# A change to a kernel

A Trainium2 kernel in raw Bass. Each change is traced through the code before it is run; then its result is given, and at the end why.

## The inputs

From the reference program:

~~~python
kernel_name = 'mk_gnn_preln_d1_gnn_r8_b86b4c'
_drawn_inputs = setup_inputs
def setup_inputs(seed: int=0):
    np.random.seed(seed)
    _w = jnp.asarray
    def _rec_inputs():
        import jax
        import jax.numpy as jnp
        _gk = jax.random.key(seed)
        x = -0.000202 + 1 * jax.random.normal(jax.random.fold_in(_gk, 1), (12500, 64), jnp.float32)
        src = jax.random.randint(jax.random.fold_in(_gk, 2), (400000,), 0, 12500, jnp.int32)
        dst = jax.random.randint(jax.random.fold_in(_gk, 3), (400000,), 0, 12500, jnp.int32)
        _o = jnp.argsort(dst, stable=True)
        src = src[_o]
        dst = dst[_o]
        return (x, src, dst)
    x, src, dst = _rec_inputs()
    def _L0_gnn_setup():
        import jax, jax.numpy as jnp
        import numpy as np
        N = 12500
        E = 150000
        D = 64
        L = 3
        key = jax.random.key(seed)
        ks = jax.random.split(key, 8)
        s = 1.0 / np.float32(np.sqrt(D))
        x = jax.random.normal(ks[0], (N, D), jnp.float32)
        edge_index = jax.random.randint(ks[1], (2, E), 0, N, dtype=jnp.int32)
        W1 = jax.random.normal(ks[2], (L, D, D), jnp.float32) * s
        b1 = jnp.zeros((L, D), jnp.float32)
        W2 = jax.random.normal(ks[3], (L, D, D), jnp.float32) * s
        b2 = jnp.zeros((L, D), jnp.float32)
        Wf = jax.random.normal(ks[4], (D, D), jnp.float32) * s
        bf = jnp.zeros((D,), jnp.float32)
        return {'x': x, 'edge_index': edge_index, 'W1': W1, 'b1': b1, 'W2': W2, 'b2': b2, 'Wf': Wf, 'bf': bf}
    _L0_gnn_all = _L0_gnn_setup()
    _L0_gnn_in = {k: v for k, v in _L0_gnn_all.items() if k in ('W1', 'b1', 'W2', 'b2', 'Wf', 'bf')}
    del _L0_gnn_all
    return {'x': x, 'src': src, 'dst': dst, 'L0_gnn_W1': _L0_gnn_in['W1'], 'L0_gnn_b1': _L0_gnn_in['b1'], 'L0_gnn_W2': _L0_gnn_in['W2'], 'L0_gnn_b2': _L0_gnn_in['b2'], 'L0_gnn_Wf': _L0_gnn_in['Wf'], 'L0_gnn_bf': _L0_gnn_in['bf']}
def setup_inputs(seed=0):
    import zlib
    import numpy as np
    out = dict(_drawn_inputs(seed))
    spreads = {'L0_gnn_b1': (0.0, 0.1), 'L0_gnn_b2': (0.0, 0.1), 'L0_gnn_bf': (0.0, 2.0)}
    factors = {'x': 119.276}
    for name, (base, spread) in spreads.items():
        noise = np.random.default_rng([zlib.crc32(name.encode()), seed]).standard_normal(out[name].shape)
        drawn = base * np.exp(spread * noise) if base else spread * noise
        out[name] = jnp.asarray(drawn.astype(out[name].dtype))
    for name, factor in factors.items():
        out[name] = (out[name] * factor).astype(out[name].dtype)
    return out
~~~

## The kernel

This version passes the check below. Parts that the changes do not touch are left out, as marked.

~~~python
from contextlib import ExitStack
import numpy as np
import concourse.bass as bass
# ... lines 4 to 10 stand in the diff
P = 128
N, D, L, E = 12500, 64, 3, 400000
KT = -(-N // P)
# ... lines 14 to 21 stand in the diff
GRAN = 16
ROWS = E // GRAN
FAN = 32
TOP = -(-ROWS // FAN)
LAST_START = ROWS - WIN // GRAN
# ... lines 27 to 34 stand in the diff
ROUND = 12582912.0
BIG = 1 << 24
BATCH = 2
BKEYS = BATCH * TRIO
# ... lines 39 to 53 stand in the diff
LN_SUM_TO_MEAN = 1.0 / D
def gnn_kernel(nc, x, src, dst, W1, b1, W2, b2, Wf, bf, out):
    ctx = ExitStack()
    with ctx:
        def sb(name, shape, dt):
            return ctx.enter_context(nc.sbuf_tensor(name, shape, dt))
# ... lines 60 to 66 left out
        h0_dram = scratch("h0_dram", (NP, D), F32)
        h_dram = scratch("h_dram", (NP, D), F32)
# ... lines 69 to 75 stand in the diff
        W1s = sb("W1s", [P, L, D], F32)
        W2s = sb("W2s", [D, L, D], F32)
        Wfs = sb("Wfs", [D, D], F32)
        b1s = sb("b1s", [D, L], F32)
        b2s = sb("b2s", [D, L], F32)
        b2row = sb("b2row", [P, L, D], F32)
        bfrow = sb("bfrow", [P, D], F32)
# ... lines 83 to 88 stand in the diff
        node_hi = sb("node_hi", [P, WT], F32)
        cnt = sb("cnt", [P, WT], F32)
        row = sb("row", [P, WT], F32)
        row_i = sb("row_i", [P, WT], I32)
        start_i = sb("start_i", [P, WT], I32)
# ... lines 94 to 107 stand in the diff
            if len(shape) == 2:
                v = v.rearrange("p (a b) -> p a b", a=shape[0])
            if len(shape) == 3:
                v = v.rearrange("p (a b c) -> p a b c", a=shape[0], b=shape[1])
            return v, at + n
        dst_t, at = view(0, [PC], I32, PK)
        src_t, at = view(at, [PC], I32, PK)
        pa, at = view(at, [PC], F32, PK)
        pb, at = view(at, [PC], F32, PK)
        pc, at = view(at, [PC], I32, PK)
        firsts, at = view(at, [ROWS // PK], I32, PK)
        first_i, at = view(at, [TOP], I32, 1)
        first_f, at = view(at, [TOP], F32, 1)
        keys, at = view(0, [4 * WT, KEYS], F16)
        win, end = view(at, [WT, WIN], I32)
        win_row, end = view(end, [WT, WIN], I32)
        win_rowf = win_row.bitcast(F32)
# ... lines 125 to 140 stand in the diff
        V, at = view(at, [SBC], F32, D)
        x_t, at = view(at, [SBT, D], F32)
        out_t, at = view(at, [SBT, D], F32)
        tile_h, at = view(0, [D], F32)
        tile_agg, at = view(at, [D], F32)
        tile_x, at = view(at, [D], F32)
        tile_z, at = view(at, [D], F32)
        tile_hn, at = view(at, [D], F32)
        tile_m, at = view(at, [D], F32)
        zT_g, at = view(at, [P], F32, D)
        uT_g, at = view(at, [P], F32, D)
        hT_g, at = view(at, [P], F32, D)
        vT_g, at = view(at, [P], F32, D)
        e_dst, at = view(at, [1], I32)
        e_src, at = view(at, [1], I32)
        e_to, at = view(at, [1], I32)
        e_srcf, at = view(at, [1], F32)
        e_seen, at = view(at, [1], F32)
        e_msg, at = view(at, [D], F32)
        e_agg, at = view(at, [D], F32)
        e_diag, at = view(at, [P], F32)
# ... lines 162 to 182 stand in the diff
        es = [{n: sem(f"edges_{n}_{l}") for n in (
            "dst_loaded", "src_loaded", "messages", "sums", "vector", "tensor", "added")} for l in range(L)]
        counts_loaded = [sem(f"counts_loaded_{r}") for r in range(RING)]
        counts_stored = [s["counts_stored_0"], s["counts_stored_1"]]
        chain = [0]
        def link(ins, eng):
            chain[0] += 1
            ins.then_inc(s["vector_chain"], 1)
            eng.wait_ge(s["vector_chain"], chain[0])
        passed = {e: sem(f"waits_passed_{e}") for e in ("sync", "scalar", "tensor", "gpsimd")}
        def wait_alone(eng, semaphore, value):
            eng.wait_ge(semaphore, value)
            if not isinstance(value, int):
                eng.sem_inc(passed[{"SP": "sync", "Activation": "scalar", "PE": "tensor", "Pool": "gpsimd"}[eng.engine.name]], 1)
# ... lines 197 to 199 left out
        EDGE_CHUNKS = E // P
        def tiles_before(kind, l, t):
            each = TILE_SIGNALS[kind]
            return t * each[l + 1] + KT * sum(each[:l + 1])
        def general(eng, tile, edges):
            eng.wait_ge(s["verdict"], 2)
            fine = eng.value_load(good_i[0:1, 0:1], min_val=0, max_val=1)
            with eng.If(fine < 1):
                for l in range(-1, L):
                    if tile is not None:
                        with eng.Fori(0, KT - 1) as i:
# ... lines 211 to 216 left out
        def _(sp):
# ... lines 218 to 238 left out
            sp.wait_ge(s["h0_made"], 1)
# ... lines 240 to 268 stand in the diff
                    if l == L - 1:
                        load_x(i)
# ... lines 271 to 288 stand in the diff
                n = TAIL if isinstance(i, int) else P
                sp.dma_start(tile_h, (h0_dram if l <= 0 else h_dram)[rows, :]).then_inc(gs["loaded"], 16)
                if l >= 0:
                    sp.dma_start(tile_agg, agg_dram[rows, :]).then_inc(gs["loaded"], 16)
# ... lines 293 to 315 left out
        def _(pool):
            nc.gpsimd.memset(msg[:, KT - 1, :], 0.0).then_inc(s["x_padded"], 1)
            pool.wait_ge(s["x_padded"], 1)
            pool.dma_start(msg[:, 0:KT - 1, :], x[0:(KT - 1) * P, :].rearrange("(k p) d -> p k d", p=P)).then_inc(
# ... lines 320 to 336 stand in the diff
            pool.wait_ge(s["firsts_stored"], 32)
            for t in range(WT):
# ... lines 339 to 347 left out
            pool.wait_ge(s["h0_kept"], -(-KT // 4))
            pool.wait_ge(s["keys_kept"], WT)
# ... lines 350 to 356 stand in the diff
                            [P, KEYS, 2])).then_inc(s["keys_copied"], 1)
                if not first:
                    pool.wait_ge(s["hidden0_done"], i)
                nc.gpsimd.tensor_copy(hS[:], hT[0:D, ds(i * 2 * P, 2 * P)]).then_inc(s["h_copied"], 1)
# ... lines 361 to 363 left out
            for l in range(L):
                pool.wait_ge(s["peak_made"], l + 1)
                nc.gpsimd.partition_all_reduce(scal[:, l, 1:2], scal[:, l, 0:1], P, bass.bass_isa.ReduceOp.max).then_inc(
                    s["peak_shared"], 1)
                if l == L - 1:
# ... lines 369 to 375 stand in the diff
            def edges(l):
# ... lines 377 to 391 left out
        def _(dve):
            v = nc.vector
            dve.wait_ge(s["dst_loaded"], 16)
            v.tensor_copy(firsts, dst_t.rearrange("p (c g) -> p c g", g=GRAN)[:, :, 0]).then_inc(s["firsts_made"], 1)
            dve.wait_ge(s["src_loaded"], 16)
# ... lines 397 to 408 stand in the diff
            v.tensor_copy(first_f, first_i).then_inc(s["tops_cast"], 1)
# ... lines 410 to 443 left out
            v.tensor_scalar(start_i[:], row[:], float(LAST_START), None, ALU.min).then_inc(s["starts_found"], 1)
            dve.wait_ge(s["windows_gathered"], 16 * WT)
            link(v.tensor_scalar(win_row, win, LO_BITS, None, ALU.arith_shift_right), dve)
            link(v.tensor_scalar(win, win, (1 << LO_BITS) - 1, None, ALU.bitwise_and), dve)
# ... lines 448 to 462 stand in the diff
                    last = v.tensor_copy(trio[OVER:P, :, :, 2], over[OVER:P, :, :, 1])
                last.then_inc(s["keys_kept"], 1)
            dve.wait_ge(s["keys_kept"], WT)
            def hot_tile(i, first):
                def compare_keys(out, width, key):
                    v_shape = [P, BKEYS, width // 2, 2]
                    return v.tensor_tensor(
# ... lines 470 to 490 stand in the diff
            dve.wait_ge(s["h0_stored"], 16)
# ... lines 492 to 502 stand in the diff
                v.tensor_reduce(c[0], peak[:, 0:peaks], AX.X, ALU.max).then_inc(s["peak_made"], 1)
                dve.wait_ge(s["peak_shared"], l + 1)
# ... lines 505 to 508 left out
                v.tensor_scalar(c[5], c[4], 2.0 ** 14, None, ALU.mult).then_inc(s["scale_made"], 1)
                for n in range(SPLIT):
                    t = slice(n * SBT, (n + 1) * SBT)
# ... lines 512 to 561 stand in the diff
            v.tensor_tensor(good_i[:], good[0:1, 2:3], good[0:1, 3:4], ALU.mult).then_inc(s["verdict"], 1)
            def tile(l, i):
                if l == -1 and isinstance(i, int):
                    v.memset(msg[:], 0.0).then_inc(gs["zeros_made"], 1)
# ... lines 566 to 603 left out
        def _(act):
# ... lines 605 to 607 left out
            for n in range(-(-KT // 4)):
                w = min(4, KT - 4 * n) * P
                act.wait_ge(s["h0_turned"], n + 1)
                last = a.copy(hT[0:D, n * 4 * P:n * 4 * P + w], ps[0:D, 2 + n % 2, 0:w])
# ... lines 612 to 626 stand in the diff
                        a.activation(uS[:], ps[0:D, 6, 0:2 * P], ACT.Relu, bias=b1s[:, 0:1]).then_inc(
                            s["hidden0_kept"], 1)
            keep_tile(0, True)
            with act.Fori(1, BUILD) as i:
                keep_tile(i, False)
            def epilogue(l, i):
                g = i + l * SB
                for b in range(SBB):
                    act.wait_ge(s["u_done"], g * SBB + b + 1)
                    a.activation(U[:, b * NB:(b + 1) * NB], ps[0:D, 4 + b % 2, 0:NB], ACT.Relu,
                                 bias=b1s[:, l:l + 1]).then_inc(s["u_kept"], 1)
# ... lines 638 to 646 stand in the diff
                    act.wait_ge(s["v_done"], g * SBB + b + 1)
                    a.activation(V[:, b * NB:(b + 1) * NB], ps[0:D, 4 + b % 2, 0:NB], ACT.Relu,
                                 bias=b1s[:, l + 1:l + 2]).then_inc(s["v_kept"], 1)
# ... lines 650 to 660 left out
            def tile(l, i):
# ... lines 662 to 670 left out
                if l < L - 1:
                    act.wait_ge(gs["tensor"], pe_before + (2 if l == -1 else 5))
                    a.activation(vT_g, ps[0:D, 4, 0:P], relu, bias=b1s[:, l + 1:l + 2]).then_inc(gs["scalar"], 1)
            general(act, tile, None)
# ... lines 675 to 681 stand in the diff
                last = t.matmul(ps[:, j, 0:half], ones[0:1, :], first_f[:, j * half:(j + 1) * half], start=True, stop=True)
            last.then_inc(s["tops_spread"], 1)
            pe.wait_ge(s["h0_made"], 1)
            for n in range(-(-KT // 4)):
# ... lines 686 to 689 left out
                last.then_inc(s["h0_turned"], 1)
            pe.wait_ge(s["keys_made"], 1)
            for n in range(WT):
# ... lines 693 to 699 stand in the diff
            pe.wait_ge(s["weights_loaded"], 16 * 8)
# ... lines 701 to 729 stand in the diff
                        for k in range(2):
                            last = t.matmul(ps[:, 7, k * D:(k + 1) * D], uS[:, k * P:(k + 1) * P], W2s[:, 0, :],
                                            start=True, stop=True)
                        last.then_inc(s["message0_done"], 1)
            multiply_tile(0, True)
            with pe.Fori(1, BUILD) as i:
                multiply_tile(i, False)
            def mlp_stage(l, i, n):
# ... lines 738 to 761 left out
                else:
# ... lines 763 to 769 left out
                    for k in range(7):
                        c = (7 * w + k) * P
                        last = t.matmul(ps[:, 6 + w, k * D:(k + 1) * D], frm[:, c:c + P], weights, start=True, stop=True)
                    last.then_inc(s["m_done"], 1)
# ... lines 774 to 789 stand in the diff
                    if c < CH - 1:
                        last.then_inc(s["counts_used"], 1)
# ... lines 792 to 843 left out
~~~

## The check

Each version is built for the chip and then run in the instruction-level simulator with its race detector on. The run must end, and the outputs must be finite and agree with the reference within bounds. A version can fail by a data race, a semaphore race, a deadlock, NaN or inf, wrong values, a read of memory that it has not written, or a refusal by the build. The simulator fills memory that was never written with NaN and refuses most reads of bytes that still belong to an earlier tile.

## Change 1, to the kernel above

~~~diff
--- before.py
+++ after.py
@@ -4,7 +4,7 @@
 from concourse import mybir
 from concourse.alu_op_type import AluOpType as ALU
 F32, F16, F8 = mybir.dt.float32, mybir.dt.float16, mybir.dt.float8e4
-I32, U8 = mybir.dt.int32, mybir.dt.uint8
+I32, U16, U8 = mybir.dt.int32, mybir.dt.uint16, mybir.dt.uint8
 ACT = mybir.ActivationFunctionType
 AX = mybir.AxisListType
 ds = bass.ds
@@ -14,8 +14,10 @@
 NP = KT * P
 TAIL = N - (KT - 1) * P
 GN = 4
+HALF = NP // 2
+HALF_T = KT // 2
 HI = P // GN
-LO = NP // HI
+LO = HALF // HI
 TG = P // GN
 MAIN, OVER = 128, 64
 WIN = MAIN + OVER
@@ -27,8 +29,10 @@
 WT = -(-KT * TG // P)
 PAIRS = TG // 2
 TRIO = 3
-KEYS = 2 * PAIRS * TRIO
-COUNT_UNIT = 16.0
+KINDS = 3
+KEYS = KINDS * PAIRS * TRIO
+NIBBLE = 16
+COUNT_UNIT = 2.0 ** -9
 LO_BITS = 9
 PK = 100
 PC = E // PK
@@ -39,15 +43,20 @@
 HOTS = 4
 PSLOTS = 3
 BUILD = KT // 2
-IPAIRS = 2 * PAIRS
+TB = PAIRS // BATCH
+IB = 2 * TB
+MESSAGES = 2 * P
+HIST = 3 * P
 NB = 448
 SBB = 4
 SBC = NB * SBB
+SBH = SBC // 2
 SBT = SBC // P
 SB = NP // SBC
 CK = 7
 CH = KT // CK
 RING = 4
+WIDE = 2
 SLOT_LOADS = [len(range(s, CH, RING)) for s in range(RING)]
 SPLIT = SB
 EPS = 1e-5
@@ -69,7 +78,7 @@
         m_dram = scratch("m_dram", (NP, D), F32)
         agg_dram = scratch("agg_dram", (NP, D), F32)
         counts_rows = counts_dram.rearrange("k g p n -> (k g p n)").rearrange(
-            "(c k r s) -> c r k s", k=CK, r=P, s=NP)
+            "(c k r s) -> c r k s", k=CK, r=P, s=HALF)
         hT = sb("hT", [P, NP], F32)
         msg = sb("msg", [P, KT, D], F32)
         parts = sb("parts", [P, KT, P], F16)
@@ -83,6 +92,7 @@
         ident = sb("ident", [P, P], F32)
         ident16 = sb("ident16", [P, P], F16)
         ones = sb("ones", [P, P], F32)
+        ones16 = sb("ones16", [P, 2], F16)
         iota = sb("iota", [P, LO], F16)
         node_i = sb("node_i", [P, WT], I32)
         node = sb("node", [P, WT], F32)
@@ -94,14 +104,14 @@
         stat = sb("stat", [P, 4, KT], F32)
         peak = sb("peak", [P, BUILD], F32)
         scal = sb("scal", [P, L, 8], F32)
-        finite = sb("finite", [P, SBB * SB], F32)
+        found = sb("found", [P, 2, BUILD], F32)
         good = sb("good", [P, 4], F32)
         good_i = sb("good_i", [1, 1], I32)
         pad_i = sb("pad_i", [1, TOP * FAN - ROWS], I32)
         ARENA = 95232
         arena = sb("arena", [P, ARENA], U8)
         def view(at, shape, dt, rows=P):
-            size = {F32: 4, I32: 4, F16: 2, F8: 1}[dt]
+            size = {F32: 4, I32: 4, F16: 2, U8: 1}[dt]
             n = size * int(np.prod(shape))
             assert at % 4 == 0 and at + n <= ARENA
             v = arena[0:rows, at:at + n].bitcast(dt)
@@ -125,16 +135,19 @@
         fan, end = view(end, [WT, FAN], I32)
         fan_f, _ = view(at, [WT, FAN], F32)
         compare, _ = view(at, [TOP], F32)
-        col_key, end = view(ARENA - 4 * WT * 2 * P, [WT, 2 * P], F16)
+        col_key, end = view(ARENA - 2 * KINDS * WT * 2 * P, [WT, 2 * P], F16)
         row_key, end = view(end, [WT, 2 * P], F16)
+        weight, end = view(end, [WT, 2 * P], F16)
+        assert end <= ARENA
         hot_c, at = view(at, [HOTS, BKEYS, LO], F16)
         hot_r, at = view(at, [HOTS, BKEYS, P], F16)
-        stage, at = view(at, [2 * TG, LO], F8)
-        assert at <= ARENA - 2 * WT * 2 * P
+        hot_w, at = view(at, [HOTS, BKEYS, P], F16)
+        stage, at = view(at, [2 * TG, LO], U8)
         key_now = sb("key_now", [P, 2, KEYS, 2], F16)
         hS = sb("hS", [D, 2 * P], F32)
         uS = sb("uS", [D, 2 * P], F32)
-        ring, at = view(0, [RING, CK * SBC], F8)
+        ring, at = view(0, [RING, CK * SBH], U8)
+        spread, at = view(at, [WIDE, 2, CK * SBH], U8)
         zP, at = view(at, [SBC], F32)
         U, at = view(at, [SBC], F32, D)
         hN, at = view(at, [SBC], F32, D)
@@ -162,21 +175,19 @@
         e_same, at = view(at, [P], F32)
         e_before, at = view(at, [P], F32)
         below, at = view(at, [P], F32)
-        in_key, _ = view(0, [WT, WIN], F32)
-        zero_zP = sb("zero_zP", [P, NB], F32)
         ps = ctx.enter_context(nc.psum_tensor("ps", [P, 8, 512], F32))
         s = {n: sem(n) for n in (
             "dst_loaded", "src_loaded", "x_loaded", "weights_loaded", "constants_made", "pad_made", "x_padded",
             "firsts_made", "firsts_stored", "tops_loaded", "tops_cast", "tops_spread",
             "packed_made", "packed_stored", "rows_found", "fans_gathered", "starts_found", "windows_gathered",
             "vector_chain", "variance_made", "root_made", "h0_made", "h0_stored", "h0_turned", "h0_kept", "h_zeroed",
-            "keys_made", "keys_turned", "keys_kept", "keys_copied", "hots_made", "pair_multiplied", "pair_kept",
+            "keys_made", "keys_turned", "keys_kept", "keys_copied", "rows_made", "hots_made", "batch_multiplied", "batch_kept", "found_kept",
             "counts_stored_0", "counts_stored_1",
             "h_copied", "hidden0_done", "hidden0_kept", "message0_done", "message_kept",
-            "peak_found", "finite_found", "peak_made", "peak_shared", "scale_made", "upper_made", "parts_made",
-            "counts_used", "sums_done", "sums_read", "u_done", "u_kept", "h_done", "h_kept", "h_saved",
+            "peak_found", "peak_made", "peak_shared", "scale_made", "upper_made", "parts_made",
+            "counts_unpacked", "counts_used", "sums_done", "sums_read", "u_done", "u_kept", "h_done", "h_kept", "h_saved",
             "v_done", "v_kept", "m_done", "m_kept", "x_again", "out_done", "out_made", "out_read", "out_stored",
-            "zeros_made", "good_made", "good_shared", "verdict",
+            "good_made", "good_shared", "verdict",
         )}
         gs = {n: sem("general_" + n) for n in (
             "tensor", "scalar", "vector", "loaded", "stored", "zeros_made", "agg_cleared", "below_made")}
@@ -240,29 +251,27 @@
             sp.dma_start(h0_dram.rearrange("(k p) d -> p k d", p=P), msg[:]).then_inc(s["h0_stored"], 16)
             with sp.Fori(0, BUILD) as i:
                 for u in range(2):
-                    wait_alone(sp, s["pair_kept"], i * IPAIRS + (u + 1) * PAIRS)
+                    wait_alone(sp, s["batch_kept"], i * IB + (u + 1) * TB)
                     sp.dma_start(counts_dram[ds(i * 2 + u, 1)].rearrange("k g p n -> p (k g) n"),
-                                 stage[:, u * TG:(u + 1) * TG, :].bitcast(U8)).then_inc(counts_stored[u], 16)
+                                 stage[:, u * TG:(u + 1) * TG, :]).then_inc(counts_stored[u], 16)
             sp.wait_ge(counts_stored[0], 16 * BUILD)
             sp.wait_ge(counts_stored[1], 16 * BUILD)
-            sp.wait_ge(s["verdict"], 1)
             def load_stretch(sbase, l, first):
                 g = sbase + l * SB
                 for c in range(CH):
                     r = c % RING
                     if c >= RING:
-                        wait_alone(sp, s["counts_used"], g * (CH - 1) + (c - RING + 1))
+                        wait_alone(sp, s["counts_unpacked"], g * CH + (c - RING + 1))
                     elif not first:
                         before = max(k for k in range(CH) if k % RING == r)
-                        if before == CH - 1:
-                            wait_alone(sp, s["sums_done"], g * SBB)
-                        else:
-                            wait_alone(sp, s["counts_used"], g * (CH - 1) + (before + 1 - (CH - 1)))
-                    sp.dma_start(ring[:, r, :].rearrange("p (k n) -> p k n", k=CK).bitcast(U8),
-                                 counts_rows[c][:, :, ds(sbase * SBC, SBC)]).then_inc(counts_loaded[r], 16)
+                        wait_alone(sp, s["counts_unpacked"], g * CH + (before + 1 - CH))
+                    sp.dma_start(ring[:, r, :].rearrange("p (k n) -> p k n", k=CK),
+                                 counts_rows[c][:, :, ds(sbase * SBH, SBH)]).then_inc(counts_loaded[r], 16)
             def load_x(sbase):
-                sp.dma_start(x_t, x[ds((sbase - 1) * SBC, SBC), :].rearrange("(k p) d -> p k d", p=P)).then_inc(
-                    s["x_again"], 16)
+                for w in range(2):
+                    sp.dma_start(x_t[:, 7 * w:7 * w + 7, :],
+                                 x[ds((sbase - 1) * SBH + w * HALF, SBH), :].rearrange("(k p) d -> p k d", p=P)).then_inc(
+                        s["x_again"], 16)
             for l in range(L):
                 load_stretch(0, l, l == 0)
                 with sp.Fori(1, SB) as i:
@@ -271,18 +280,22 @@
                     load_stretch(i, l, False)
                     if l == L - 1:
                         wait_alone(sp, s["out_made"], 2 * i)
-                        sp.dma_start(out[ds((i - 1) * SBC, SBC), :].rearrange("(k p) d -> p k d", p=P), out_t).then_inc(
-                            s["out_stored"], 16)
+                        for w in range(2):
+                            sp.dma_start(out[ds((i - 1) * SBH + w * HALF, SBH), :].rearrange("(k p) d -> p k d", p=P),
+                                         out_t[:, 7 * w:7 * w + 7, :]).then_inc(s["out_stored"], 16)
             sp.wait_ge(s["out_made"], 2 * (SB - 1))
-            last = (SB - 1) * SBC
-            sp.dma_start(x_t[:, 0:SBT - 1, :], x[last:last + (SBT - 1) * P, :].rearrange("(k p) d -> p k d", p=P)).then_inc(
-                s["x_again"], 16)
-            sp.dma_start(x_t[0:TAIL, SBT - 1, :], x[last + (SBT - 1) * P:N, :]).then_inc(s["x_again"], 16)
+            last = (SB - 1) * SBH
+            pieces = [(slice(0, 7), last, P), (slice(7, SBT - 1), last + HALF, P), (slice(SBT - 1, SBT), (KT - 1) * P, TAIL)]
+            for t, at, n in pieces:
+                rows = (t.stop - t.start - 1) * P + n
+                sp.dma_start(x_t[0:n, t, :], x[at:at + rows, :].rearrange("(k p) d -> p k d", p=n)).then_inc(
+                    s["x_again"], 16)
             sp.wait_ge(s["out_made"], 2 * SB)
-            sp.dma_start(out[last:last + (SBT - 1) * P, :].rearrange("(k p) d -> p k d", p=P),
-                         out_t[:, 0:SBT - 1, :]).then_inc(s["out_stored"], 16)
-            sp.dma_start(out[last + (SBT - 1) * P:N, :], out_t[0:TAIL, SBT - 1, :]).then_inc(s["out_stored"], 16)
-            sp.wait_ge(s["out_stored"], 16 * (SB + 1))
+            for t, at, n in pieces:
+                rows = (t.stop - t.start - 1) * P + n
+                sp.dma_start(out[at:at + rows, :].rearrange("(k p) d -> p k d", p=n), out_t[0:n, t, :]).then_inc(
+                    s["out_stored"], 16)
+            sp.wait_ge(s["out_stored"], 16 * (2 * (SB - 1) + 3))
             sp.wait_ge(s["h0_stored"], 16)
             def tile(l, i):
                 rows = ds(i * P, P)
@@ -320,17 +333,18 @@
                 s["x_loaded"], 16)
             pool.dma_start(msg[0:TAIL, KT - 1, :], x[(KT - 1) * P:N, :]).then_inc(s["x_loaded"], 16)
             nc.gpsimd.memset(pad_i[:], BIG).then_inc(s["pad_made"], 1)
+            nc.gpsimd.memset(ones16[:], 1.0).then_inc(s["constants_made"], 1)
             nc.gpsimd.memset(ones[:], 1.0).then_inc(s["constants_made"], 1)
             nc.gpsimd.iota(iota[:], pattern=[[1, LO]], base=0, channel_multiplier=0,
                            allow_small_or_imprecise_dtypes=True).then_inc(s["constants_made"], 1)
             nc.gpsimd.iota(node_i[:], pattern=[[GN * P, WT]], base=0, channel_multiplier=GN).then_inc(
                 s["constants_made"], 1)
-            pool.wait_ge(s["constants_made"], 3)
+            pool.wait_ge(s["constants_made"], 4)
             nc.gpsimd.affine_select(out=ident[:], in_=ones[:], compare_op=ALU.is_equal, fill=0.0, base=0,
                                     pattern=[[-1, P]], channel_multiplier=1).then_inc(s["constants_made"], 1)
-            pool.wait_ge(s["constants_made"], 4)
+            pool.wait_ge(s["constants_made"], 5)
             nc.gpsimd.tensor_copy(ident16[:], ident[:]).then_inc(s["constants_made"], 1)
-            pool.wait_ge(s["constants_made"], 5)
+            pool.wait_ge(s["constants_made"], 6)
             nc.gpsimd.memset(hT[D:P, :], 0.0).then_inc(s["h_zeroed"], 1)
             pool.wait_ge(s["h_zeroed"], 1)
             pool.wait_ge(s["rows_found"], 1)
@@ -350,7 +364,7 @@
             def copy_h(i, first):
                 for u in range(2):
                     if not first:
-                        pool.wait_ge(s["hots_made"], (i * 2 + u - 1) * (PAIRS // BATCH))
+                        pool.wait_ge(s["hots_made"], (i * 2 + u - 1) * TB)
                     nc.gpsimd.tensor_copy(
                         key_now[:, u, :, :],
                         keys[:, ds(i * 2 + u, 1), :].rearrange("p a k -> p (a k)").unsqueeze(2).to_broadcast(
@@ -369,7 +383,9 @@
                     break
                 with pool.Fori(0, SB) as i:
                     pool.wait_ge(s["h_kept"], (i + l * SB) * SBB + SBB)
-                    nc.gpsimd.tensor_copy(hT[0:D, ds(i * SBC, SBC)], hN).then_inc(s["h_saved"], 1)
+                    for w in range(2):
+                        nc.gpsimd.tensor_copy(hT[0:D, ds(i * SBH + w * HALF, SBH)], hN[:, w * SBH:(w + 1) * SBH]).then_inc(
+                            s["h_saved"], 1)
             pool.wait_ge(s["good_made"], 1)
             nc.gpsimd.partition_all_reduce(good[:, 2:4], good[:, 0:2], P, bass.bass_isa.ReduceOp.add).then_inc(
                 s["good_shared"], 1)
@@ -397,12 +413,12 @@
             link(v.tensor_scalar(pa, src_t, 1.0 / LO, -0.5 + 1.0 / 1024, ALU.mult, ALU.add), dve)
             link(v.tensor_scalar(pb, pa, ROUND, ROUND, ALU.add, ALU.subtract), dve)
             link(v.scalar_tensor_tensor(pc, pb, -float(LO), src_t, ALU.mult, ALU.add), dve)
-            link(v.scalar_tensor_tensor(src_t, dst_t, float(HI), pb, ALU.mult, ALU.add), dve)
-            v.tensor_scalar(dst_t, src_t, LO_BITS, None, ALU.logical_shift_left).then_inc(s["vector_chain"], 1)
-            chain[0] += 1
-            dve.wait_ge(s["vector_chain"], chain[0])
+            link(v.tensor_scalar(pa, src_t, float(HALF), HI - 0.5, ALU.is_ge, ALU.mult), dve)
+            link(v.tensor_tensor(pb, pb, pa, ALU.subtract), dve)
+            link(v.scalar_tensor_tensor(pa, dst_t, float(HI), pb, ALU.mult, ALU.add), dve)
+            link(v.tensor_scalar(dst_t, pa, float(1 << LO_BITS), None, ALU.mult), dve)
             v.tensor_tensor(pc, dst_t, pc, ALU.bitwise_or).then_inc(s["packed_made"], 1)
-            dve.wait_ge(s["constants_made"], 3)
+            dve.wait_ge(s["constants_made"], 4)
             link(v.tensor_copy(node[:], node_i[:]), dve)
             link(v.tensor_scalar(node_hi[:], node[:], float(HI), None, ALU.mult), dve)
             dve.wait_ge(s["tops_loaded"], 16)
@@ -448,15 +464,19 @@
             link(v.tensor_tensor(win_rowf, win_row, node_hi[:].unsqueeze(2).to_broadcast([P, WT, WIN]),
                                  ALU.subtract), dve)
             link(v.tensor_scalar(row_key[:, :, 0:WIN], win_rowf, float(P), -1.0, ALU.min, ALU.max), dve)
+            link(v.tensor_scalar(win_rowf, win, float(1 << (LO_BITS - 1)), NIBBLE - 1.0, ALU.is_ge, ALU.mult), dve)
+            link(v.tensor_scalar(weight[:, :, 0:WIN], win_rowf, 1.0, None, ALU.add), dve)
+            link(v.tensor_scalar(win, win, (1 << (LO_BITS - 1)) - 1, None, ALU.bitwise_and), dve)
             link(v.tensor_copy(col_key[:, :, 0:WIN], win), dve)
-            link(v.tensor_copy(row_key[:, :, WIN:2 * P], row_key[:, :, MAIN:WIN]), dve)
+            for key in (row_key, weight):
+                link(v.tensor_copy(key[:, :, WIN:2 * P], key[:, :, MAIN:WIN]), dve)
             v.tensor_copy(col_key[:, :, WIN:2 * P], col_key[:, :, MAIN:WIN]).then_inc(s["keys_made"], 1)
             for t in range(WT):
                 dve.wait_ge(s["keys_turned"], t + 1)
                 bank = ps[:, 4 + t % 4, :].bitcast(F16).rearrange("p (a g) -> p a g", a=8)
                 to = keys[:, 4 * t:4 * t + 4, :]
-                for j in range(2):
-                    trio = to[:, :, j * (KEYS // 2):(j + 1) * (KEYS // 2)].rearrange("p k (g n) -> p k g n", n=TRIO)
+                for j in range(KINDS):
+                    trio = to[:, :, j * PAIRS * TRIO:(j + 1) * PAIRS * TRIO].rearrange("p k (g n) -> p k g n", n=TRIO)
                     v.tensor_copy(trio[:, :, :, 0:2], bank[:, 2 * j, :].rearrange("p (k g two) -> p k g two", k=4, two=2))
                     over = bank[:, 2 * j + 1, :].rearrange("p (k g two) -> p k g two", k=4, two=2)
                     v.tensor_copy(trio[0:OVER, :, :, 2], over[0:OVER, :, :, 0])
@@ -470,33 +490,45 @@
                         out.rearrange("p c (m two) -> p c m two", two=2),
                         iota[:, 0:width].rearrange("p (m two) -> p m two", two=2).unsqueeze(1).to_broadcast(v_shape),
                         key.unsqueeze(2).to_broadcast(v_shape), ALU.is_equal)
-                for q in range(0, IPAIRS, BATCH):
-                    u, slot = q // PAIRS, q // BATCH % HOTS
-                    if q % PAIRS == 0:
+                v_shape = [P, BKEYS, P // 2, 2]
+                for q in range(IB):
+                    u, slot = q // TB, q % HOTS
+                    if q % TB == 0:
                         dve.wait_ge(s["keys_copied"], i * 2 + u + 1)
-                    if not first or q >= HOTS * BATCH:
-                        dve.wait_ge(s["pair_multiplied"], i * IPAIRS + q - (HOTS - 1) * BATCH)
-                    k = q % PAIRS * TRIO
-                    compare_keys(hot_r[:, slot, :, :], P, key_now[:, u, k:k + BKEYS, :])
-                    k += KEYS // 2
-                    compare_keys(hot_c[:, slot, :, :], LO, key_now[:, u, k:k + BKEYS, :]).then_inc(s["hots_made"], 1)
-                    if q == 16:
+                    if not first or q >= HOTS:
+                        dve.wait_ge(s["batch_multiplied"], i * IB + q - HOTS + 1)
+                    k = [(n * TB + q % TB) * BKEYS for n in range(KINDS)]
+                    compare_keys(hot_r[:, slot, :, :], P, key_now[:, u, k[0]:k[0] + BKEYS, :]).then_inc(s["rows_made"], 1)
+                    compare_keys(hot_c[:, slot, :, :], LO, key_now[:, u, k[1]:k[1] + BKEYS, :])
+                    dve.wait_ge(s["rows_made"], i * IB + q + 1)
+                    v.tensor_tensor(hot_w[:, slot, :, :].rearrange("p c (m two) -> p c m two", two=2),
+                                    hot_r[:, slot, :, :].rearrange("p c (m two) -> p c m two", two=2),
+                                    key_now[:, u, k[2]:k[2] + BKEYS, :].unsqueeze(2).to_broadcast(v_shape),
+                                    ALU.mult).then_inc(s["hots_made"], 1)
+                    if q == 1 and not first:
+                        count_found(i - 1)
+                    if q == 8:
                         dve.wait_ge(s["message0_done"], i + 1)
-                        v.tensor_tensor(msg[:, ds(i * 2, 2), :], ps[:, 7, 0:2 * D].rearrange("p (k d) -> p k d", k=2),
+                        v.tensor_tensor(msg[:, ds(i * 2, 2), :], ps[:, 7, MESSAGES:MESSAGES + 2 * D].rearrange("p (k d) -> p k d", k=2),
                                         b2row[:, 0:1, :].to_broadcast([P, 2, D]), ALU.add).then_inc(s["message_kept"], 1)
-                    if q == 18:
+                    if q == 9:
                         dve.wait_ge(s["message_kept"], i + 1)
                         v.tensor_reduce(peak[:, ds(i, 1)], msg[:, ds(i * 2, 2), :].rearrange("p k d -> p (k d)"), AX.X,
                                         ALU.max, apply_absolute_value=True).then_inc(s["peak_found"], 1)
+            def count_found(i):
+                dve.wait_ge(s["batch_multiplied"], (i + 1) * IB)
+                rows = ps[:, 6:8, HIST:HIST + TG]
+                v.tensor_reduce(found[:, 0, ds(i, 1)], rows, AX.XY, ALU.add)
+                v.tensor_reduce(found[:, 1, ds(i, 1)], rows, AX.XY, ALU.max).then_inc(s["found_kept"], 1)
             dve.wait_ge(s["h0_stored"], 16)
             hot_tile(0, True)
             with dve.Fori(1, BUILD) as i:
                 hot_tile(i, False)
-            dve.wait_ge(counts_stored[0], 16 * BUILD)
-            dve.wait_ge(counts_stored[1], 16 * BUILD)
-            link(v.tensor_scalar(in_key, row_key[:, :, 0:WIN], 0.0, None, ALU.is_ge), dve)
-            link(v.scalar_tensor_tensor(in_key, row_key[:, :, 0:WIN], P - 1.0, in_key, ALU.is_le, ALU.mult), dve)
-            v.tensor_reduce(good[:, 0:1], in_key, AX.XY, ALU.add).then_inc(s["verdict"], 1)
+            count_found(BUILD - 1)
+            dve.wait_ge(s["found_kept"], BUILD)
+            v.tensor_reduce(good[:, 0:1], found[:, 0, :], AX.X, ALU.add)
+            link(v.tensor_reduce(good[:, 1:2], found[:, 1, :], AX.X, ALU.max), dve)
+            v.tensor_scalar(good[:, 1:2], good[:, 1:2], NIBBLE - 1.0, None, ALU.is_le).then_inc(s["good_made"], 1)
             def scale_and_split(l, peaks):
                 c = [scal[:, l, j:j + 1] for j in range(8)]
                 dve.wait_ge(s["peak_found"], BUILD + l * 2 * SB)
@@ -512,50 +544,69 @@
                     dve.wait_ge(s["upper_made"], l * SPLIT + n + 1)
                     v.scalar_tensor_tensor(parts[:, t, D:P], msg[:, t, :], c[5], parts[:, t, 0:D], ALU.mult,
                                            ALU.subtract).then_inc(s["parts_made"], 1)
-            def epilogue(l, i):
+            def unpack(sbase, l, c, after):
+                g = sbase + l * SB + after
+                dve.wait_ge(counts_loaded[c % RING], (g * SLOT_LOADS[c % RING] + c // RING + 1) * 16)
+                if c >= WIDE:
+                    dve.wait_ge(s["counts_used"], g * (CH - 1) + c - WIDE + 1)
+                elif not (isinstance(g, int) and g == 0):
+                    if c == WIDE - 1:
+                        dve.wait_ge(s["sums_done"], g * SBB)
+                    else:
+                        dve.wait_ge(s["counts_used"], g * (CH - 1))
+                packed = ring[:, c % RING, :].bitcast(U16)
+                v.tensor_scalar(spread[:, c % WIDE, 0, :].bitcast(U16), packed, 0x0F0F, None, ALU.bitwise_and)
+                v.tensor_scalar(spread[:, c % WIDE, 1, :].bitcast(U16), packed, 4, 0x0F0F, ALU.logical_shift_right,
+                                ALU.bitwise_and).then_inc(s["counts_unpacked"], 1)
+            def read_sums(l, i):
                 g = i + l * SB
                 for b in range(SBB):
                     dve.wait_ge(s["sums_done"], g * SBB + b + 1)
                     if l and b == 0:
-                        dve.wait_ge(s["h_saved"], l * SB)
+                        dve.wait_ge(s["h_saved"], 2 * l * SB)
                     cols = slice(b * NB, (b + 1) * NB)
                     v.scalar_tensor_tensor(zP[:, cols], ps[:, b, 0:NB], scal[:, l, 6:7],
-                                           hT[:, ds(i * SBC + b * NB, NB)], ALU.mult, ALU.add).then_inc(s["sums_read"], 1)
-                    if l == 0:
-                        dve.wait_ge(s["sums_read"], g * SBB + b + 1)
-                        v.tensor_scalar(zero_zP[:], zP[:, cols], 0.0, None, ALU.mult).then_inc(s["zeros_made"], 1)
-                        dve.wait_ge(s["zeros_made"], g * SBB + b + 1)
-                        v.tensor_reduce(finite[:, ds(i * SBB + b, 1)], zero_zP[:], AX.X, ALU.add).then_inc(
-                            s["finite_found"], 1)
-                for w in range(2):
-                    bank = ps[:, 6 + w, 0:7 * D].rearrange("p (k d) -> p k d", d=D)
-                    dve.wait_ge(s["m_done"], g * 2 + w + 1)
-                    if l < L - 1:
-                        t = ds(i * SBT + 7 * w, 7)
-                        v.tensor_tensor(msg[:, t, :], bank, b2row[:, l + 1:l + 2, :].to_broadcast([P, 7, D]),
-                                        ALU.add).then_inc(s["m_kept"], 1)
-                        dve.wait_ge(s["m_kept"], g * 2 + w + 1)
-                        v.tensor_reduce(peak[:, ds(i * 2 + w, 1)], msg[:, t, :].rearrange("p k d -> p (k d)"), AX.X,
-                                        ALU.max, apply_absolute_value=True).then_inc(s["peak_found"], 1)
-                    else:
-                        t = slice(7 * w, 7 * w + 7)
-                        if w == 0 and not (isinstance(i, int) and i == 0):
-                            dve.wait_ge(s["out_stored"], 16 * i)
-                        v.tensor_tensor(out_t[:, t, :], bank, bfrow[:].unsqueeze(1).to_broadcast([P, 7, D]),
-                                        ALU.add).then_inc(s["m_kept"], 1)
-                        dve.wait_ge(s["m_kept"], g * 2 + w + 1)
-                        dve.wait_ge(s["x_again"], 16 * i + (32 if isinstance(i, int) and i == SB - 1 else 16))
-                        v.tensor_tensor(out_t[:, t, :], out_t[:, t, :], x_t[:, t, :], ALU.add).then_inc(s["out_made"], 1)
+                                           hT[:, ds(i * SBH + b // 2 * HALF + b % 2 * NB, NB)], ALU.mult,
+                                           ALU.add).then_inc(s["sums_read"], 1)
+            def finish(l, i, w):
+                g = i + l * SB
+                bank = ps[:, 6 + w, 0:7 * D].rearrange("p (k d) -> p k d", d=D)
+                dve.wait_ge(s["m_done"], g * 2 + w + 1)
+                if l < L - 1:
+                    t = ds(i * 7 + w * HALF_T, 7)
+                    v.tensor_tensor(msg[:, t, :], bank, b2row[:, l + 1:l + 2, :].to_broadcast([P, 7, D]),
+                                    ALU.add).then_inc(s["m_kept"], 1)
+                    dve.wait_ge(s["m_kept"], g * 2 + w + 1)
+                    v.tensor_reduce(peak[:, ds(i * 2 + w, 1)], msg[:, t, :].rearrange("p k d -> p (k d)"), AX.X,
+                                    ALU.max, apply_absolute_value=True).then_inc(s["peak_found"], 1)
+                else:
+                    t = slice(7 * w, 7 * w + 7)
+                    if w == 0 and not (isinstance(i, int) and i == 0):
+                        dve.wait_ge(s["out_stored"], 32 * i)
+                    v.tensor_tensor(out_t[:, t, :], bank, bfrow[:].unsqueeze(1).to_broadcast([P, 7, D]),
+                                    ALU.add).then_inc(s["m_kept"], 1)
+                    dve.wait_ge(s["m_kept"], g * 2 + w + 1)
+                    dve.wait_ge(s["x_again"], 32 * i + (48 if isinstance(i, int) and i == SB - 1 else 32))
+                    v.tensor_tensor(out_t[:, t, :], out_t[:, t, :], x_t[:, t, :], ALU.add).then_inc(s["out_made"], 1)
+            def stretch(l, i, first, final):
+                if not first:
+                    read_sums(l, i - 1)
+                for c in range(1, CH):
+                    unpack(i, l, c, 0)
+                    if c in (8, 9) and not first:
+                        finish(l, i - 1, c - 8)
+                if not final:
+                    unpack(i, l, 0, 1)
+            unpack(0, 0, 0, 0)
             for l in range(L):
                 scale_and_split(l, BUILD if l == 0 else 2 * SB)
-                epilogue(l, 0)
+                stretch(l, 0, True, False)
                 with dve.Fori(1, SB - 1) as i:
-                    epilogue(l, i)
-                epilogue(l, SB - 1)
-                if l == 0:
-                    dve.wait_ge(s["finite_found"], SB * SBB)
-                    link(v.tensor_reduce(good[:, 1:2], finite[:], AX.X, ALU.add), dve)
-                    v.tensor_scalar(good[:, 1:2], good[:, 1:2], 0.0, None, ALU.is_equal).then_inc(s["good_made"], 1)
+                    stretch(l, i, False, False)
+                stretch(l, SB - 1, False, l == L - 1)
+                read_sums(l, SB - 1)
+                finish(l, SB - 1, 0)
+                finish(l, SB - 1, 1)
             dve.wait_ge(s["good_shared"], 1)
             link(v.tensor_scalar(good[:, 2:3], good[:, 2:3], float(E), None, ALU.is_equal), dve)
             link(v.tensor_scalar(good[:, 3:4], good[:, 3:4], float(P), None, ALU.is_equal), dve)
@@ -612,19 +663,20 @@
                 last.then_inc(s["h0_kept"], 1)
             act.wait_ge(s["weights_loaded"], 16 * 8)
             def keep_tile(i, first):
-                for q in range(IPAIRS):
-                    u, j, slot = q // PAIRS, q % PAIRS, q % PSLOTS
-                    if j == 0 and not first:
-                        act.wait_ge(counts_stored[u], i * 16)
-                    wait_alone(act, s["pair_multiplied"], i * IPAIRS + q + 1)
-                    g = u * TG + 2 * j
-                    a.activation(stage[:, g:g + 2, :], ps[:, 2 * slot:2 * slot + 2, 0:LO], ACT.Copy, scale=COUNT_UNIT,
-                                 saturate=False).then_inc(s["pair_kept"], 1)
-                    if q == 6:
+                for q in range(IB):
+                    slot = q % PSLOTS
+                    if q % TB == 0 and not first:
+                        act.wait_ge(counts_stored[q // TB], i * 16)
+                    wait_alone(act, s["batch_multiplied"], i * IB + q + 1)
+                    g = q * 2 * BATCH
+                    a.activation(stage[:, g:g + 2 * BATCH, :].rearrange("p (pair k) n -> p k pair n", k=2),
+                                 ps[:, 2 * slot:2 * slot + 2, 0:BATCH * LO].rearrange("p k (pair n) -> p k pair n", n=LO),
+                                 ACT.Copy).then_inc(s["batch_kept"], 1)
+                    if q == 3:
                         act.wait_ge(s["hidden0_done"], i + 1)
                         if not first:
                             act.wait_ge(s["message0_done"], i)
-                        a.activation(uS[:], ps[0:D, 6, 0:2 * P], ACT.Relu, bias=b1s[:, 0:1]).then_inc(
+                        a.activation(uS[:], ps[0:D, 7, 0:2 * P], ACT.Relu, bias=b1s[:, 0:1]).then_inc(
                             s["hidden0_kept"], 1)
             keep_tile(0, True)
             with act.Fori(1, BUILD) as i:
@@ -638,9 +690,9 @@
                 for b in range(SBB):
                     act.wait_ge(s["h_done"], g * SBB + b + 1)
                     if b == 0 and l < L - 1 and not (isinstance(i, int) and g == 0):
-                        act.wait_ge(s["h_saved"], g)
+                        act.wait_ge(s["h_saved"], 2 * g)
                     if b == 0 and l == L - 1:
-                        act.wait_ge(s["h_saved"], (L - 1) * SB)
+                        act.wait_ge(s["h_saved"], 2 * (L - 1) * SB)
                     a.activation(hN[:, b * NB:(b + 1) * NB], ps[0:D, 4 + b % 2, 0:NB], ACT.Identity,
                                  bias=b2s[:, l:l + 1]).then_inc(s["h_kept"], 1)
                 for b in range(SBB if l < L - 1 else 0):
@@ -675,7 +727,7 @@
         @block.tensor
         def _(pe):
             t = nc.tensor
-            pe.wait_ge(s["constants_made"], 5)
+            pe.wait_ge(s["constants_made"], 6)
             pe.wait_ge(s["tops_cast"], 1)
             half = TOP // 2
             for j in range(2):
@@ -693,7 +745,7 @@
                 if n >= 4:
                     pe.wait_ge(s["keys_kept"], n - 3)
                 bank = ps[:, 4 + n % 4, :].bitcast(F16).rearrange("p (a g) -> p a g", a=8)
-                for j, key in enumerate((row_key, col_key)):
+                for j, key in enumerate((row_key, col_key, weight)):
                     for k in range(2):
                         last = t.transpose(bank[:, 2 * j + k, :], key[:, n, k * P:(k + 1) * P], ident16[:])
                 last.then_inc(s["keys_turned"], 1)
@@ -701,34 +753,40 @@
             pe.wait_ge(s["h0_kept"], -(-KT // 4))
             pe.wait_ge(s["keys_kept"], WT)
             def multiply_tile(i, first):
-                for q in range(IPAIRS):
-                    hot, base, slot = q // BATCH % HOTS, q % BATCH * TRIO, q % PSLOTS
-                    if q % BATCH == 0:
-                        wait_alone(pe, s["hots_made"], i * (IPAIRS // BATCH) + q // BATCH + 1)
+                for q in range(IB):
+                    hot, slot = q % HOTS, q % PSLOTS
+                    wait_alone(pe, s["hots_made"], i * IB + q + 1)
                     if q >= PSLOTS:
-                        wait_alone(pe, s["pair_kept"], i * IPAIRS + q - PSLOTS + 1)
+                        wait_alone(pe, s["batch_kept"], i * IB + q - PSLOTS + 1)
                     elif not first:
-                        before = max(k for k in range(IPAIRS) if k % PSLOTS == slot)
-                        wait_alone(pe, s["pair_kept"], i * IPAIRS + before + 1 - IPAIRS)
-                    for k in range(2):
-                        prod = ps[:, 2 * slot + k, 0:LO]
+                        before = max(k for k in range(IB) if k % PSLOTS == slot)
+                        wait_alone(pe, s["batch_kept"], i * IB + before + 1 - IB)
+                    if q == 0 and not first:
+                        wait_alone(pe, s["found_kept"], i)
+                    for n in range(2 * BATCH):
+                        pair, k = n // 2, n % 2
                         half = slice(k * OVER, (k + 1) * OVER)
-                        t.matmul(prod, hot_r[:, hot, base + k, :], hot_c[:, hot, base + k, :], start=True, stop=False)
-                        last = t.matmul(prod, hot_r[half, hot, base + 2, :], hot_c[half, hot, base + 2, :], start=False,
-                                        stop=True)
-                    last.then_inc(s["pair_multiplied"], 1)
-                    if q == 4:
+                        main, over = pair * TRIO + k, pair * TRIO + 2
+                        prod = ps[:, 2 * slot + k, pair * LO:(pair + 1) * LO]
+                        t.matmul(prod, hot_w[:, hot, main, :], hot_c[:, hot, main, :], start=True, stop=False)
+                        t.matmul(prod, hot_w[half, hot, over, :], hot_c[half, hot, over, :], start=False, stop=True)
+                        column = HIST + q * BATCH + pair
+                        count = ps[:, 7 - k, column:column + 1]
+                        t.matmul(count, hot_r[:, hot, main, :], ones16[:, 0:1], start=True, stop=False)
+                        last = t.matmul(count, hot_r[half, hot, over, :], ones16[half, 0:1], start=False, stop=True)
+                    last.then_inc(s["batch_multiplied"], 1)
+                    if q == 2:
                         wait_alone(pe, s["h_copied"], i + 1)
                         if not first:
                             wait_alone(pe, s["hidden0_kept"], i)
-                        t.matmul(ps[0:D, 6, 0:2 * P], W1s[0:D, 0, :], hS[:], start=True, stop=True).then_inc(
+                        t.matmul(ps[0:D, 7, 0:2 * P], W1s[0:D, 0, :], hS[:], start=True, stop=True).then_inc(
                             s["hidden0_done"], 1)
-                    if q == 12:
+                    if q == 6:
                         wait_alone(pe, s["hidden0_kept"], i + 1)
                         if not first:
                             wait_alone(pe, s["message_kept"], i)
                         for k in range(2):
-                            last = t.matmul(ps[:, 7, k * D:(k + 1) * D], uS[:, k * P:(k + 1) * P], W2s[:, 0, :],
+                            last = t.matmul(ps[:, 7, MESSAGES + k * D:MESSAGES + (k + 1) * D], uS[:, k * P:(k + 1) * P], W2s[:, 0, :],
                                             start=True, stop=True)
                         last.then_inc(s["message0_done"], 1)
             multiply_tile(0, True)
@@ -774,16 +832,15 @@
             def multiply_stretch(l, i, first):
                 g = i + l * SB
                 for c in range(CH):
-                    r = c % RING
-                    wait_alone(pe, counts_loaded[r], (g * SLOT_LOADS[r] + c // RING + 1) * 16)
+                    wait_alone(pe, s["counts_unpacked"], g * CH + c + 1)
                     for k in range(c * CK, (c + 1) * CK):
                         if first and k % SBT == 0:
                             pe.wait_ge(s["parts_made"], l * SPLIT + k // SBT + 1)
                         for b in range(SBB):
                             if k == 0 and not (isinstance(i, int) and g == 0):
                                 wait_alone(pe, s["sums_read"], g * SBB + b + 1 - SBB)
-                            at = (k % CK) * SBC + b * NB
-                            last = t.matmul(ps[:, b, 0:NB], parts[:, k, :], ring[:, r, at:at + NB], start=k == 0,
+                            at = (k % CK) * SBH + b % 2 * NB
+                            last = t.matmul(ps[:, b, 0:NB], parts[:, k, :], spread[:, c % WIDE, b // 2, at:at + NB].bitcast(F8), start=k == 0,
                                             stop=k == KT - 1)
                             if k == KT - 1:
                                 last.then_inc(s["sums_done"], 1)
~~~

### Trace

1. The diff, in order.
 - Constants: U16 is added. HALF=6272, HALF_T=49, LO=6272//32=196, KINDS=3, KEYS=144, COUNT_UNIT=2^-9, TB=8, IB=16, SBH=896, WIDE=2.
 - DRAM and tiles: `counts_rows` gets s=HALF; `ones16` and `found` arrive; `finite`, `in_key` and `zero_zP` go.
 - Arena: `weight`, `hot_w` and `spread` arrive; `stage` and `ring` become U8.
 - Semaphores: `pair_*` become `batch_*`; `rows_made`, `found_kept` and `counts_unpacked` arrive; finite/zeros go.
 - SP: `sp.wait_ge(s["verdict"], 1)` is removed; x and out transfers are split in two halves.
 - Pool: `ones16` memset, constants counts raised by one, `h_saved` incremented twice per stretch.
 - DVE: new packing, a weight key, `hot_w`, `count_found`, `unpack`, reordered epilogue; the verdict increment beside `in_key` is removed.
 - ACT: one copy per batch; hidden0 is read from bank 7.
 - PE: weighted products, histogram columns in banks 6 and 7, and the F8 view of `spread`.

2. Packing arithmetic. `pa = (src>=6272)*31.5`, then `pb -= pa`, then `dst*32+pb`, then times 512. For src=6272, pb=32, so 32-31.5=0.5, giving dst*16384+256. The low part is 0..195, below bit 8. dst*32+63 stays below 2^19, and one fractional bit keeps fp32 exact. For src=195, 195/196-0.5+1/1024=0.4959 rounds to 0; src=196 gives 0.501, which rounds to 1. Each step is linked, and `pc` is formed before `pb` is altered. The numbers hold.

3. Unpacked weights. `win & 511`, then `is_ge 256` times 15, plus 1, gives 1 or 16, and `win & 255` leaves the column. The stage byte is low + 16*high, at most 255 when both nibbles are at most 15. Masking with 0x0F0F and shifting by 4 gives bytes 0..15. As fp8e4, bytes 0..7 are n*2^-9 and 8..15 are (8+m)*2^-9, again n*2^-9, which matches COUNT_UNIT. Where COUNT_UNIT enters the scale is in left-out lines.

4. Arena bytes. keys 0..28800; win ..48000; win_row ..67200; fan ..70400. col_key starts at 95232-38400=56832, row_key at 69632, weight at 82432, end 95232. Does col_key trample win_row (48000..67200)? The last read of `win_rowf` is the linked write of `weight`, before `tensor_copy(col_key...)`. That overlap is dead data.
 hot_c ends at 38208, hot_r at 44352, hot_w at 50496, stage at 63040. stage overlaps col_key, but ACT writes it only after `batch_multiplied`, and PE gets there only after `keys_kept` reaches WT, so after every transpose. Ordered.

5. fan now lies at 67200..70400, inside `pc` (64000..80000), which the packed store reads on partitions 0..99. Previously fan sat at 57600..60800, in `pb`. Is the fan gather ordered after `packed_stored`? The gather follows `rows_found` and `firsts_stored` 32; the gather bodies and the wait on `packed_stored` are left out. This stays an open possible race.

6. Build-loop handshakes. First trip: DVE q=0..3 run with no multiply wait; q=4 waits batch_multiplied 1. PE q=3 waits batch_kept 1. Trip i=1: DVE q=0 waits 13, q=1 waits 14, then `count_found(0)` waits 16 and increments `found_kept` to 1. PE q=0 waits `hots_made` 17 and `found_kept` 1. DVE does not need PE's q=0 of trip 1 to reach it, so no cycle. PE slot reuse: q=0 has slot 0, before=15, wait i*16; q=1 has before=13, wait i*16-2. Last trip: `count_found(48)` brings `found_kept` to 49=BUILD. Closed.

7. PSUM groups. Products occupy columns 0..391 of banks 0..5. Bank 7 holds hidden0 0..255, messages 256..383 and counts 384..415; bank 6 holds counts. Each start/stop group ends before the next start in its bank, so no partial sum loses its bits.
 Concurrent banks: ACT reads `ps[0:D, 7, 0:2 * P]` after `hidden0_done`, following its copy of q=3. PE at q=4 needs only batch_kept i*16+2 and writes a count column in bank 7. DVE's message read at q=8 likewise meets later counts. The columns are disjoint, but the Trainium skill's PSUM page says two engines on one bank and quadrant collide whatever the columns. Nothing orders these. It is a real hazard, dependent on overlap; if the detector works by bytes it does not appear.

8. Stretches. `counts_unpacked` is g*14+c+1 on PE. DVE at c=2 waits counts_used g*13+1, which PE gives after chunk 0. Chunk 13 waits g*13+12, met by chunk 11. Next chunk 0 waits (g+1)*13, i.e. after chunk 12; slot 0 last held chunk 12. Chunk 1 waits sums_done (g+1)*4, for chunk 13. PE's next k==0 waits sums_read, given by `read_sums(l, i-1)` at the start of the next stretch, and chunk 1's unpack follows that read. SP ring reuse waits on `counts_unpacked`. No cycle. `spread` is 25088 B after a 25088 B ring, total 50176, equal to the former ring.

9. Output counts. x_again per trip is 32, the last needs 32*6+48=240, and SP gives 6*32+48=240. out_stored ends at 32*6+48=240, matching `16 * (2 * (SB - 1) + 3)`=240. `h_saved` is 14 per layer, and both consumers use 2*. Constants: four increments, then 5, then 6. These agree.

10. Removed increments. Before, `verdict` rose twice: once at `v.tensor_reduce(good[:, 0:1], in_key, ...).then_inc(s["verdict"], 1)` and once at `v.tensor_tensor(good_i[:], ...).then_inc(s["verdict"], 1)`. The first is deleted. The lines that replace it end in `.then_inc(s["good_made"], 1)`, a different semaphore. Pool's `good_made` wait of 1 is met, and so is `good_shared`.

11. Who waits on `verdict`? SP's wait for 1 was deleted with it. `general` keeps `eng.wait_ge(s["verdict"], 2)`, and no hunk touches that function. It is called as `general(act, tile, None)`. After the change the printed code raises `verdict` from 0 to 1 only. Could another increment stand in the left-out lines? The passing code's two printed increments already give exactly the awaited 2, with SP waiting 1 after the first, so nothing points to a third. The wait in `general` comes before `value_load` and before the branch, so it is met even when the fast result is good. ACT stops there for ever.

12. Weighing. The verdict count is short by one on every schedule, so the kernel cannot end. The bank 7 sharing and the fan/pc overlap come earlier in time, but each depends on how races are judged or on unseen waits. The arithmetic, space and other handshakes hold. The forecast is a hang at `wait_ge(verdict, 2)`, with a data race as the second candidate.

Verdict before the run: it deadlocks (chance of passing: 4 in 100).

### Result

The version failed with a data race.

~~~text
PsumBankConflict: PSUM bank conflict (core 0): Activation READ(ps) and the earlier PE WRITE(ps) both use PSUM bank 7, partitions 0-31, and nothing orders them: the earlier instruction is PE instruction #334 and engine Activation is only synchronized with PE instructions through #315.
Prior Instruction I-4180 :  PE Matmult out=[dt.float32@ps_set+3978:[[4096, 128], [1, 1]]] in=[dt.float16@ones16_set:[[2, 128], [1, 1]], dt.float16@arena_set+19872:[[47616, 128], [1, 128]]] start_tensor_calc=True stop_tensor_calc=False tile_size=(128, 128) tile_position=(0, 0) 
Current Instruction I-3319 : ACT Activation wait:S[hidden0_done]>=1 out=[dt.float32@uS_set:[[256, 64], [1, 256]]] in=[dt.float32@ps_set+3584:[[4096, 64], [1, 256]], dt.float32@b1s_set:[[3, 64], [1, 1]], 1, 0] func=ActivationFunctionType.Relu  update:S[hidden0_kept]++1
~~~

## Trying a fix

Step 7 names this fault: ACT's I-3319 reads hidden0 in bank 7 after `hidden0_done` 1, while PE's I-4180 writes count column 394 (3978-3584) there, unordered. DVE's message read has the same exposure. Step 11's missing second `verdict` increment is mended too, by the awaited count.

~~~diff
--- before.py
+++ after.py
@@ -214,5 +214,5 @@
             return t * each[l + 1] + KT * sum(each[:l + 1])
         def general(eng, tile, edges):
-            eng.wait_ge(s["verdict"], 2)
+            eng.wait_ge(s["verdict"], 1)
             fine = eng.value_load(good_i[0:1, 0:1], min_val=0, max_val=1)
             with eng.If(fine < 1):
@@ -673,5 +673,5 @@
                                  ps[:, 2 * slot:2 * slot + 2, 0:BATCH * LO].rearrange("p k (pair n) -> p k pair n", n=LO),
                                  ACT.Copy).then_inc(s["batch_kept"], 1)
-                    if q == 3:
+                    if q == 2:
                         act.wait_ge(s["hidden0_done"], i + 1)
                         if not first:
@@ -782,4 +782,5 @@
                         t.matmul(ps[0:D, 7, 0:2 * P], W1s[0:D, 0, :], hS[:], start=True, stop=True).then_inc(
                             s["hidden0_done"], 1)
+                        wait_alone(pe, s["hidden0_kept"], i + 1)
                     if q == 6:
                         wait_alone(pe, s["hidden0_kept"], i + 1)
@@ -790,4 +791,5 @@
                                             start=True, stop=True)
                         last.then_inc(s["message0_done"], 1)
+                        wait_alone(pe, s["message_kept"], i + 1)
             multiply_tile(0, True)
             with pe.Fori(1, BUILD) as i:
~~~

PE now writes no count column until ACT has read hidden0 and DVE the messages. ACT's read moves to q == 2, needing only three finished batches; DVE's at q == 8 needs five where PE has seven, so neither wait closes a cycle. `verdict` reaches the awaited 1. The chief risk is an unseen fault in the unpacking or in left-out MLP lines. Chance of passing: 77 in 100.

The patched version passed the check.

The run confirms that the version with both bank 7 waits and `verdict` at 1 passes; it was not run on a chip. The patch cures the fault, but PE also holds back products in other banks, giving up their overlap with the two reads. The `verdict` edit and each wait had no run alone. "PE now writes no count column until" is false as put: `q == 2` comes after that batch's counts, so only later ones are held.

## Why change 1 failed

Rule (message, and the Trainium skill's PSUM page): two engines on one bank and quadrant must be ordered, even on disjoint columns. In its build loop, the kernel above kept hidden0 alone in bank 6 and messages alone in bank 7, each handed over by its own semaphores. By the skill page, overlap on a chip raises `PSUM_COLLISION` and mostly corrupts the read; it depends on timing and was not run.

The trace in hindsight. Step 7 found the fault, including that "Nothing orders these", but then made it "dependent on overlap" and allowed for a detector that "works by bytes". Step 12 repeated this and put it below the hang. The rule cited in step 7 is by bank and quadrant, and the accesses have no ordering wait, so a race detector needs no actual overlap. PE can issue q=4 to q=6 before ACT's read, and that point is reached in the first trip. `general` comes after all the layers.

Steps 10 and 11 read a second fault from the printed lines: one `verdict` increment against `eng.wait_ge(s["verdict"], 2)`. The patched version waits for 1. The hang itself was not seen, because the race stopped the run first.

The open question in step 5, `fan` over `pc`, rests on left-out waits. The patched version leaves that layout alone and passes the check.

To carry over. When a change puts a new matmul output into a PSUM bank that another engine reads or writes, check that every matmul write to that bank and quadrant is ordered with that access, whatever the columns. An unordered pair early in the program comes before a certain hang at its end.
